# A change to a kernel

A Trainium2 kernel in raw Bass. Each change is traced through the code before it is run; then its result is given, and at the end why.

## The inputs

From the reference program:

~~~python
kernel_name = 'mk_gnn_preln_d1_gnn_r8_98e71b'
_drawn_inputs = setup_inputs
def setup_inputs(seed: int=0):
    np.random.seed(seed)
    _w = jnp.asarray
    def _rec_inputs():
        import jax
        import jax.numpy as jnp
        _gk = jax.random.key(seed)
        x = -0.0005121 + 1.001 * jax.random.normal(jax.random.fold_in(_gk, 1), (12500, 64), jnp.float32)
        _s = jax.random.randint(jax.random.fold_in(_gk, 2), (100000,), 0, 12500, jnp.int32)
        _d = jax.random.randint(jax.random.fold_in(_gk, 3), (100000,), 0, 12500, jnp.int32)
        _loop = jnp.arange(12500, dtype=jnp.int32)
        src = jnp.concatenate([_s, _d, _loop])
        dst = jnp.concatenate([_d, _s, _loop])
        _o = jnp.argsort(dst, stable=True)
        src = src[_o]
        dst = dst[_o]
        edge_weight1 = jax.random.uniform(jax.random.fold_in(_gk, 12), (212500, 1), jnp.float32, 0.0, 0.999999)
        return (x, src, dst, edge_weight1)
    x, src, dst, edge_weight1 = _rec_inputs()
    def _L0_gnn_setup():
        import jax, jax.numpy as jnp
        import numpy as np
        N_NODES = 6250
        N_EDGES = 100000
        NODE_NF = 64
        HIDDEN_NF = 128
        def _linear_params(key, fan_in, fan_out):
            kw, kb = jax.random.split(key)
            bound = 1.0 / np.sqrt(fan_in)
            W = jax.random.uniform(kw, (fan_in, fan_out), minval=-bound, maxval=bound, dtype=jnp.float32)
            b = jax.random.uniform(kb, (fan_out,), minval=-bound, maxval=bound, dtype=jnp.float32)
            return (W, b)
        key = jax.random.key(seed)
        ks = jax.random.split(key, 8)
        h = jax.random.normal(ks[0], (N_NODES, NODE_NF), dtype=jnp.float32)
        row = jax.random.randint(ks[1], (N_EDGES,), 0, N_NODES)
        col = jax.random.randint(ks[2], (N_EDGES,), 0, N_NODES)
        dist = jax.random.uniform(ks[3], (N_EDGES, 1), dtype=jnp.float32)
        eW1, eb1 = _linear_params(ks[4], 2 * NODE_NF + 1, HIDDEN_NF)
        eW2, eb2 = _linear_params(ks[5], HIDDEN_NF, HIDDEN_NF)
        nW1, nb1 = _linear_params(ks[6], HIDDEN_NF + NODE_NF, HIDDEN_NF)
        nW2, nb2 = _linear_params(ks[7], HIDDEN_NF, NODE_NF)
        return {'h': h, 'row': row, 'col': col, 'dist': dist, 'eW1': eW1, 'eb1': eb1, 'eW2': eW2, 'eb2': eb2, 'nW1': nW1, 'nb1': nb1, 'nW2': nW2, 'nb2': nb2}
    _L0_gnn_all = _L0_gnn_setup()
    _L0_gnn_in = {k: v for k, v in _L0_gnn_all.items() if k in ('eW1', 'eb1', 'eW2', 'eb2', 'nW1', 'nb1', 'nW2', 'nb2')}
    del _L0_gnn_all
    return {'x': x, 'src': src, 'dst': dst, 'edge_weight1': edge_weight1, 'L0_gnn_eW1': _L0_gnn_in['eW1'], 'L0_gnn_eb1': _L0_gnn_in['eb1'], 'L0_gnn_eW2': _L0_gnn_in['eW2'], 'L0_gnn_eb2': _L0_gnn_in['eb2'], 'L0_gnn_nW1': _L0_gnn_in['nW1'], 'L0_gnn_nb1': _L0_gnn_in['nb1'], 'L0_gnn_nW2': _L0_gnn_in['nW2'], 'L0_gnn_nb2': _L0_gnn_in['nb2']}
def setup_inputs(seed=0):
    import zlib
    import numpy as np
    out = dict(_drawn_inputs(seed))
    spreads = {}
    factors = {'edge_weight1': 43.543, 'L0_gnn_eb1': 2.706, 'L0_gnn_nb1': 4.602}
    for name, (base, spread) in spreads.items():
        noise = np.random.default_rng([zlib.crc32(name.encode()), seed]).standard_normal(out[name].shape)
        drawn = base * np.exp(spread * noise) if base else spread * noise
        out[name] = jnp.asarray(drawn.astype(out[name].dtype))
    for name, factor in factors.items():
        out[name] = (out[name] * factor).astype(out[name].dtype)
    return out
~~~

## The kernel

This version passes the check below. Parts that the changes do not touch are left out, as marked.

~~~python
import concourse.bass as bass
from concourse import mybir
from contextlib import ExitStack
N, NF, HF = 12500, 64, 128
E = 212500
P = 128
NB = (N + P - 1) // P
NPAD = NB * P
LAST = N - (NB - 1) * P
NBIN = NB + 1
C = 1664
LASTC = E - (P - 1) * C
GC = 4
SC = 32
NS = C // SC
LR = 3
R = 1 << LR
CHB = ((SC * P + NBIN * (R - 1)) // R + NBIN + P - 1) // P
CH = CHB * P
CW = CHB * R
U = 4
# ... lines 22 to 31 left out
POSB = 13
ND = 24 - POSB
HC = SC // 2
def ge(eng, sem, val):
    if not isinstance(val, int) or val > 0:
        eng.wait_ge(sem, val)
def gnn(nc, x, src, dst, ew, eW1, eb1, eW2, eb2, nW1, nb1, nW2, nb2, out):
# ... lines 39 to 46 left out
    with ExitStack() as ctx:
# ... lines 48 to 51 left out
        iof = sb("iof", [P, P], fp32)
        iob = sb("iob", [P, P], bf16)
        pidx = sb("pidx", [P, 1], fp32)
        identf = sb("identf", [P, P], fp32)
# ... lines 56 to 59 left out
        LD = sb("LD", [P, ND, P], bf16)
        Um = sb("Um", [P, P], bf16)
        NMI = sb("NMI", [P, P], bf16)
        onesf = sb("onesf", [P, P], fp32)
# ... lines 64 to 83 left out
        VAL = part(0, 2 * C).rearrange("p (c w) -> p c w", w=2)
        SRC = part(2 * C, C).bitcast(i32)
        DST = part(3 * C, C).bitcast(i32)
        AO = [part(2 * C + k * GC * P, GC * P).rearrange("p (c a) -> p c a", a=P) for k in range(4)]
        o1 = 2 * C + 4 * GC * P
        BV = [part(o1, 16 * CW)]
        assert o1 + 16 * CW <= 4 * C
        o1 = 4 * C
        OHB = [part(o1 + k * 8 * CW, 8 * CW).rearrange("p (c b) -> p c b", b=CW) for k in range(2)]
        o1 += 16 * CW
        T32 = part(o1, C).bitcast(i32)
# ... lines 95 to 97 left out
        REC = [part(o1 + k * CW * 4, CW * 4) for k in range(4)]
# ... lines 99 to 105 left out
        BKN, LO = (P3all[:, a * C:(a + 1) * C] for a in (2, 3))
        NH = C // HC
        NQC = 4
        QC = C // NQC
        NF1 = NH // 8
        o1 = 4 * C
# ... lines 112 to 114 left out
        OB = [t[:, HD * QC:].rearrange("p (l c) -> p l c", c=QC) for t in PLN]
# ... lines 116 to 130 left out
        IO4 = sb("IO4", [P, NBIN, 4], bf16)
        GA = sb("GA", [P, 4 * U * HF], fp32)
        used = [0]
        def ga(shape, dt):
            o, used[0] = used[0], used[0] + shape[1]
# ... lines 136 to 142 stand in the diff
        lbR = ga([P, 2 * NS], fp32)
        gA = [ga([P, NS], fp32) for j in range(2)]
        dl = ga([P, NS], fp32)
        dd = ga([P, NS], fp32)
        dd3 = sb("dd3", [P, NS, 3], bf16)
        dsum = sb("dsum", [P, CHB], fp32)
        SI = ga([P, NS], fp32)
        IDX = [ga([P, CHB], i32) for k in range(4)]
        cl = ga([P, 8], fp32)
# ... lines 152 to 158 stand in the diff
        i2 = ga([P, 2 * SC], i32)
        i3 = ga([P, 2 * SC], i32)
        pki = ga([P, CW], i32)
        shi = ga([P, CW], i32)
        CB = 7
        NCH = NB // CB
        XC = [sb(f"XC{j}", [P, CB, NF], fp32) for j in range(2)]
# ... lines 166 to 174 left out
        RB = [sb(f"RB{k}", [P, U, 4], fp32) for k in range(8)]
        IX = [sb(f"IX{k}", [P, U], i32) for k in range(8)]
        G = [GA[:, k * HF:(k + 1) * HF] for k in range(4 * U)]
# ... lines 178 to 189 left out
        o1 = CH + CHB
        def ed(cols):
# ... lines 192 to 194 left out
            return ED[:, o1 - cols:o1]
        SIDE = [ed(R * 4) for k in range(4)]
        XI, SJ, S1, AIX = ed(NS + 1), ed(NS), ed(NS), ed(NS).bitcast(i32)
        ee3 = ed(NS * 3 // 2).bitcast(bf16).rearrange("p (s k) -> p s k", k=3)
        lT = ed(NS)
        MM = ed(CH // 2 + 1).bitcast(bf16)
        MT = ed(256).bitcast(bf16)
        RS = RS + [ed(HF)]
        BV = BV + [ed(16 * CW), ED[:, 2816:2816 + 16 * CW]]
        BV = [t.rearrange("p (c v b) -> p c v b", v=2, b=CW) for t in BV]
        banks = [ctx.enter_context(nc.psum_tensor(f"bk{i}", [P, 512], fp32)) for i in range(8)]
        TPb = [banks[k][:, :].bitcast(bf16)[:, 0:512] for k in range(2)]
# ... lines 207 to 213 stand in the diff
        s_x = [sem(f"s_x{j}") for j in range(2)]
        s_hq = [sem(f"s_hq{j}") for j in range(2)]
        s_rec = [sem(f"s_rec{k}") for k in range(8)]
        s_g = [sem(f"s_g{k}") for k in range(4 * U)]
# ... lines 218 to 229 left out
        NU = 2 * SC // GC
        NR = NS // 2 * NU
        OFF = 2 * NU + 2
        NSLOT = NR + NU
        def step(t):
            a = t - t % 2 * (NU + 1)
            i = a // (2 * NU) * 2 + t % 2
            return (i, a % (2 * NU) // 2) if a >= 0 and i < NS // 2 else None
        when = {x: n for n, x in enumerate(x for x in map(step, range(NSLOT)) if x)}
# ... lines 239 to 254 stand in the diff
        full = (P - 1) * C
        def stage_out(e, q):
            e.wait_ge(s["ht"], 2 * (q + 1))
            e.dma_start(hT_d[:, q * CB * P:(q + 1) * CB * P], HT[q % 2][:, :]).then_inc(s_hq[q % 2], 16)
            if q == NCH - 1:
# ... lines 260 to 272 left out
        def _(e):
            e.wait_ge(s["ms"], 3)
            for t, a, sm in ((SRC, src, s["es"]), (DST, dst, s["ed"])):
                for r0, r1 in ((0, 112), (112, P - 1)):
                    e.dma_start(t[r0:r1, :], a[r0 * C:r1 * C].rearrange("(p c) -> p c", c=C)).then_inc(sm, 16)
                e.dma_start(t[P - 1:P, 0:LASTC], a[full:E].rearrange("(p c) -> p c", c=LASTC)).then_inc(sm, 16)
# ... lines 279 to 290 left out
            def load_x(t, c0, nb, sm):
                rows = x[c0 * P:min(N, (c0 + nb) * P), :]
                k = rows.shape[0] // P
                e.dma_start(t[:, 0:k, :], rows[0:k * P, :].rearrange("(b p) f -> p b f", p=P)).then_inc(sm, 16)
                if k < nb:
                    e.dma_start(t[0:LAST, k, :], rows[k * P:, :]).then_inc(sm, 16)
            def load_next(q):
                ge(e, s["xm"], q - 1)
                if q == NCH - 1:
                    e.wait_ge(s["ms"], 4)
                load_x(XC[q % 2], q * CB, CB, s_x[q % 2])
            def side(q):
                e.wait_ge(s[f"scat{q % 4}"], 16 * CHB * (q // 4 + 1))
                e.wait_ge(s["acc"], 16 * max(1, q - 2))
# ... lines 305 to 313 stand in the diff
                        stage_out(e, q - 1)
                q = (t - OFF - 23) // 8
                if (t - OFF - 23) % 8 == 0 and 0 <= q < NS:
                    side(q)
            for k in range(4):
                e.wait_ge(s[f"scat{k}"], 16 * CHB * (NS // 4))
            e.wait_ge(s["acc"], 16 * (NS + 1))
            rg = rows_d.rearrange("(g u p) w -> p g u w", p=P, u=U)
            def load_rec(i, k):
                g = i * 8 + k
                ge(e, s["st"], g - 7)
                ge(e, s["oh"], g - 7)
# ... lines 326 to 333 left out
            e.wait_ge(s["us"], 16 * NB)
# ... lines 335 to 354 left out
        def _(e):
            e.memset(SRC[:, LASTC:C], NB * P).then_inc(s["ms"], 1)
            e.memset(DST[:, LASTC:C], 0).then_inc(s["ms"], 1)
            e.memset(TWv[:, LASTC:C], 0.0).then_inc(s["ms"], 1)
            e.iota(iof[:, :], pattern=[[1, P]], base=0, channel_multiplier=0,
                   allow_small_or_imprecise_dtypes=True).then_inc(s["io"], 1)
            e.iota(pidx[:, :], pattern=[[0, 1]], base=0, channel_multiplier=1,
                   allow_small_or_imprecise_dtypes=True).then_inc(s["io"], 1)
            e.memset(ones[:, :], 1.0).then_inc(s["io"], 1)
            e.memset(onesf[:, :], 1.0).then_inc(s["io"], 1)
            e.memset(onef[:, :], 1.0).then_inc(s["io"], 1)
            iv = INI.rearrange("p (r w) -> p r w", w=4)
            e.memset(INI, 0).then_inc(s["cst"], 1)
            e.wait_ge(s["cst"], 1)
            e.iota(iv[:, :, 1:2], pattern=[[1, IR], [0, 1]], base=0, channel_multiplier=97,
                   allow_small_or_imprecise_dtypes=True).then_inc(s["ini"], 1)
            for t, pat, b0, cm in ((SI[:, :], [[CH, NS]], TRASH, 0), (DCI, [[P, CHB]], 0, 1),
# ... lines 372 to 377 stand in the diff
                ge(e, s["so"], v - 3)
                o = v % NU * GC
                e.tensor_scalar(AO[v % 4][:, 0, :], iof[:, :], AF[v // NU % 2][:, o:o + 1], None, ALU.is_equal)\
                 .then_inc(s["a0"], 1)
            def scatter(q, c):
                if c == 0:
                    e.wait_ge(s["rec"], q + 1)
# ... lines 385 to 391 stand in the diff
                e.wait_ge(s["ai"], 1)
                e.indirect_dma_start(rec_d, bass.IndirectOffsetOnAxis(ap=AIX[0:NB, 0:1], axis=0),
                                     SIDE[0][0:NB, :], None).then_inc(s["acc"], 16)
            def join(q):
                e.wait_ge(s[f"sd{q % 4}"], 16 * (q // 4 + 1))
# ... lines 397 to 410 stand in the diff
            e.wait_ge(s_hq[1], 32 * (NCH // 2) + 16)
            def gather(i, k):
                g = i * 8 + k
                for u in range(U):
                    if u == 0:
                        ge(e, s["z1"], g - 3)
                        e.wait_ge(s["ix"], g + 1)
# ... lines 418 to 427 left out
        def _(e):
            own = [0]
            def link(ins):
                own[0] += 1
                ins.then_inc(s_v, 1)
                e.wait_ge(s_v, own[0])
            def mark(ins):
                own[0] += 1
                ins.then_inc(s_v, 1)
                return own[0]
            e.wait_ge(s["io"], 5)
# ... lines 439 to 441 left out
            e.tensor_tensor(PICK, identf[0:4 * HD, 0:4 * HD], PICK, ALU.subtract).then_inc(s["pk"], 1)
# ... lines 443 to 447 left out
            for k in range(ND):
                ins = e.scalar_tensor_tensor(out=LD[:, k, :], in0=identf[:, :], scalar=float(1 << (POSB + k)),
                                             in1=Ls[:, :], op0=ALU.mult, op1=ALU.add)
            ins.then_inc(s["cm"], 1)
            e.wait_ge(s["es"], 48)
            for q in range(NQC):
                cs = slice(q * QC, (q + 1) * QC)
# ... lines 455 to 462 left out
                for b in range(16):
                    ins = e.tensor_scalar(OB[q % 2][:, b, :], LO[:, cs], float(b), None, ALU.is_equal)
                ins.then_inc(s["o1"], 1)
# ... lines 466 to 470 left out
            e.sem_inc(s["sp"], 1)
# ... lines 472 to 485 left out
            e.wait_ge(s["io"], 11)
            def onehot(b):
# ... lines 488 to 490 left out
                e.tensor_tensor(OH[i % 2][:, u:u + 2, :, :], iota_b, bk, ALU.is_equal).then_inc(s["o2"], 1)
            for b in range(LEAD):
                onehot(b)
            e.wait_ge(s["hc"], 1)
# ... lines 495 to 500 left out
            link(e.tensor_copy(XI[:, 1:NS + 1], nI[:, :]))
            link(e.scalar_tensor_tensor(out=ccT[:, :], in0=XI[:, 1:NS + 1], scalar=1.0, in1=XI[:, 0:NS],
                                        op0=ALU.add, op1=ALU.subtract))
            e.sem_inc(s["cc"], 1)
            link(e.scalar_tensor_tensor(out=lT, in0=XI[:, 0:NS], scalar=-float(R), in1=gA[1][:, :],
                                        op0=ALU.mult, op1=ALU.add))
            e.wait_ge(s["lb"], 1)
            link(e.tensor_copy(lbT[:, :], banks[3][:, 0:NS]))
            lb2 = lbR[:, :].rearrange("p (s j) -> p s j", j=2)
            link(e.scalar_tensor_tensor(out=lb2[:, :, 0], in0=lbT[:, :], scalar=float(R), in1=lT,
# ... lines 511 to 520 stand in the diff
                link(e.tensor_scalar(cl[:, 4:5], cli[:, :], cl[:, 1:2], None, ALU.mult))
                e.sem_inc(s["tl"], 1)
            def addresses():
                e.wait_ge(s["tb"], 1)
                link(e.tensor_copy(cl[:, 5:6], banks[4][:, 0:1]))
                link(e.tensor_tensor(cl[:, 6:7], cl[:, 5:6], cl[:, 4:5], ALU.add))
                link(e.tensor_scalar(cl[:, 5:6], cl[:, 5:6], float(CPT), None, ALU.mult))
                link(e.tensor_scalar(dd[:, :], XI[:, 0:NS], cl[:, 5:6], None, ALU.add))
                e.tensor_copy(AIX, dd[:, :]).then_inc(s["ai"], 1)
                link(e.tensor_tensor(dd[:, :], dd[:, :], lbT[:, :], ALU.subtract))
                link(e.tensor_scalar(dd[:, :], dd[:, :], cl[:, 1:2], None, ALU.mult))
                link(e.scalar_tensor_tensor(out=dl[:, :], in0=SI[:, :], scalar=cl[:, 2:3], in1=dd[:, :],
                                            op0=ALU.mult, op1=ALU.add))
                e.sem_inc(s["df"], 1)
# ... lines 535 to 539 left out
            def differences():
                e.wait_ge(s["df"], 2)
# ... lines 542 to 547 left out
            def ranks(i, u):
                e.wait_ge(s["p2"], when[i, u] + 1)
                e.tensor_reduce(POS[i % 2].rearrange("p (r u) -> p r u", u=NU)[:, :, u],
                                banks[i % 2][:, 0:4 * NBIN].rearrange("p (b r) -> p r b", r=4),
                                axis=AX.X, op=ALU.max).then_inc(s["tt"], 1)
            def places(i):
                k = i % 2
                e.wait_ge(s["tt"], when[i, NU - 1] + 1)
                link(e.tensor_copy(PI[:, :], POS[k][:, :]))
                e.tensor_scalar(i1[:, :], PI[:, :], LR, P - 1, ALU.arith_shift_right, ALU.bitwise_and)
                e.tensor_scalar(i2[:, :], PI[:, :], (1 << POSB) - (1 << (7 + LR)), 7, ALU.bitwise_and,
# ... lines 559 to 565 stand in the diff
                e.wait_ge(s["ps"], m // (NU // 2) + 1)
                link_m[m] = mark(e.tensor_tensor(
                    OHB[m % 2], iof[:, 0:CW].rearrange("p (a w) -> p a w", a=1).broadcast_to([P, 8, CW]),
                    BF[k][:, o:o + 8].rearrange("p (c w) -> p c w", w=1).broadcast_to([P, 8, CW]), ALU.is_equal))
# ... lines 570 to 580 stand in the diff
                 .then_inc(s["mm"], 1)
            def records(q):
                k = q % 4
                if q >= 4:
                    e.wait_ge(s[f"scat{k}"], 16 * CHB * (q // 4))
                rec = REC[k].rearrange("p (b w) -> p b w", w=4)
                z = banks[2 + q % 2]
                e.wait_ge(s["so"], 8 * (q + 1))
                m1 = mark(e.tensor_copy(pki[:, :], z[:, 0:CW]))
                e.wait_ge(s["dd"], q + 1)
                m0 = mark(e.tensor_reduce(dsum[:, :], banks[4][:, 0:3 * CHB].rearrange("p (m k) -> p m k", k=3),
                                          axis=AX.X, op=ALU.add))
                e.tensor_copy(rec[:, :, 2:3], z[:, CW:2 * CW].rearrange("p (b w) -> p b w", w=1))\
                 .then_inc(s["up"], 1)
# ... lines 595 to 597 left out
            def indexed(q):
                k = q % 4
                rec = REC[k].rearrange("p (b w) -> p b w", w=4)
                m0, m2 = marks[q]
                e.wait_ge(s_v, m0)
                e.scalar_tensor_tensor(out=IDX[k][:, :], in0=dsum[:, :], scalar=1.0, in1=DCI,
                                       op0=ALU.mult, op1=ALU.add).then_inc(s["dr"], 1)
# ... lines 605 to 608 left out
                e.tensor_copy(rec[:, :, 0:1], shi[:, :].rearrange("p (b w) -> p b w", w=1)).then_inc(s["rec"], 1)
            def tile_blocks(k, half):
                if half == 0:
                    if k:
                        link(e.tensor_scalar(cl[:, 6:7], cl[:, 6:7], -float(NG), None, ALU.add))
                    e.tensor_scalar(MT[0:NB, 0:NG], IOT[0:NB, :],
                                    cl[0:NB, 6:7], None, ALU.is_ge).then_inc(s["m"], 1)
                else:
                    e.wait_ge(s["mb"], k + 1)
                    link(e.tensor_scalar(BT[0:1, k * NG:(k + 1) * NG], banks[0][0:1, 0:NG],
                                         float(NB - 1), float(HF), ALU.min, ALU.mult))
# ... lines 620 to 642 stand in the diff
                B = q * CB + b
                e.wait_ge(s["qc"], B + 1)
                o = HF * B
                e.tensor_tensor(RS[B % 3][:, :], banks[5 + B % 2][:, 0:HF], P3[0][:, o:o + HF],
                                ALU.subtract).then_inc(s["r1"], 1)
            def rest2(q, b):
                B = q * CB + b
                o = HF * B
# ... lines 651 to 660 stand in the diff
                if t == 0:
                    block_tiles()
                elif t == 2:
                    addresses()
                elif t == 4:
# ... lines 666 to 685 stand in the diff
            cur = b2_bc
            for q in range(3):
                e.tensor_scalar(msk[:, q:q + 1], pidx[:, :], float(q), None, ALU.is_equal)
                link(e.tensor_copy(b2s[:, q, :], cur[:, :]))
# ... lines 690 to 692 left out
            for q in range(3):
                link(e.tensor_scalar(b2s[:, q, :], b2s[:, q, :], msk[:, q:q + 1], None, ALU.mult))
            link(e.tensor_tensor(b2s[:, 0, :], b2s[:, 0, :], b2s[:, 1, :], ALU.add))
            link(e.tensor_tensor(b2s[:, 0, :], b2s[:, 0, :], b2s[:, 2, :], ALU.add))
            link(e.tensor_copy(B2[:, :, :], b2s[:, 0:1, :].broadcast_to([P, U, HF])))
            link(e.memset(AGG[:, 0:OREC], 0.0))
            for k in range(4):
                e.wait_ge(s[f"scat{k}"], 16 * CHB * (NS // 4))
            e.memset(AGG[:, OREC:NPAD], 0.0).then_inc(s["ad"], 1)
            def build(g, k, n):
# ... lines 703 to 705 left out
                for u in range(U):
                    ins = e.tensor_scalar(OHb[k % 4][:, u, :], iob[:, :], RB[k][:, u, 0:1],
                                          None, ALU.is_equal)
                ins.then_inc(s["oh"], 1)
            def weigh(i, k):
                for u in range(U):
                    e.wait_ge(s_g[k % 4 * U + u], i * 32 + (k // 4 * 16 + 16))
                    ins = e.scalar_tensor_tensor(out=G[k % 4 * U + u], in0=c_bc[:, :],
                                                 scalar=RB[k][:, u, 2:3],
                                                 in1=G[k % 4 * U + u], op0=ALU.mult, op1=ALU.add)
                ins.then_inc(s["st"], 1)
            def add(g, k):
                e.wait_ge(s["ap"], g + 1)
                vs = blocks(g, mybir.EngineType.DVE)
                for u, v in enumerate(vs):
                    e.wait_ge(s["ad"], g * U + (u + 1))
                    e.tensor_tensor(AGG[:, ds(v, P)], banks[6 + k % 2][:, u * P:(u + 1) * P],
                                    AGG[:, ds(v, P)], ALU.add).then_inc(s["ad"], 1)
            def indices(k, n):
                e.wait_ge(s_rec[k], n * 16 + 16)
                e.tensor_copy(IX[k][:, :], RB[k][:, :, 1]).then_inc(s["ix"], 1)
# ... lines 727 to 752 left out
            def bias(q):
# ... lines 754 to 758 left out
                e.tensor_tensor(t, t, nb2_bc[0:rows, :].rearrange("p (a f) -> p a f", a=1).broadcast_to([rows, k, NF]),
                                ALU.add).then_inc(s["fb"], 1)
            def hidden(c):
# ... lines 762 to 765 left out
                e.tensor_tensor(u, banks[c % 4][:, 0:w], u, ALU.add).then_inc(s["fa"], 1)
            def finish(c):
                t, rows = chunk(c)
                e.wait_ge(s["fu"], c + 1)
                e.wait_ge(s["fb"], c // QC3 + 1)
                e.tensor_tensor(t, banks[4 + c % 3][0:rows, 0:4 * NF], t, ALU.add).then_inc(s["fo"], 1)
# ... lines 772 to 779 left out
        def _(e):
            e.wait_ge(s["io"], 5)
            def warm():
                e.matmul(banks[7][:, :], ones[:, :],
                         ones[:, :].rearrange("p (a b) -> p a b", a=1).broadcast_to([P, 4, P]), start=True, stop=True)
# ... lines 785 to 787 left out
            def tally(h):
                q, f = h // (NH // NQC), h // 8
                if h % (NH // NQC) == 0:
                    e.wait_ge(s["o1"], q + 1)
# ... lines 792 to 799 left out
                if h % 8 == 7:
                    last.then_inc(s["f1"], 1)
                elif h % (NH // NQC) == NH // NQC - 1:
                    last.then_inc(s["oq"], 1)
            def pick(f):
                e.wait_ge(s["sm"], f + 1)
# ... lines 806 to 810 left out
                last.then_inc(s["rr"], 1)
            e.wait_ge(s["pk"], 1)
# ... lines 813 to 817 left out
            e.wait_ge(s["cs"], NF1)
            e.wait_ge(s["sp"], 1)
            for l in range(16):
                last = e.matmul(banks[2][:, 0:NH], SPREAD[:, l, :], CNT[:, :, l], start=(l == 0), stop=(l == 15))
            last.then_inc(s["hc"], 1)
            e.wait_ge(s["cc"], 1)
            e.matmul(banks[3][:, 0:NS], Lf[:, :], ccT[:, :], start=True, stop=True).then_inc(s["lb"], 1)
            e.wait_ge(s["cm"], 1)
            def ladder(i, u):
                z = banks[i % 2][:, 0:4 * NBIN]
                oh = OH[i % 2].rearrange("p u b r -> p u (b r)")
                e.wait_ge(s["o2"], 8 * i + u // 2 + 1)
# ... lines 830 to 838 stand in the diff
                    e.matmul(z, Um[:, :], oh[:, u - 1, :], start=False, stop=False, skip_group_check=True)
                e.matmul(z, LD[:, min(u, ND - 1), :], oh[:, u, :], start=False, stop=(u == NU - 1), skip_group_check=True)\
                 .then_inc(s["p2"], 1)
            def place(v):
                q = v // 8
                if v % 8 == 0:
                    ge(e, s["up"], q - 1)
# ... lines 846 to 851 stand in the diff
                                    BV[v // 2 % 3][:, v % 2 * GC + k, :, :].rearrange("p v b -> p (v b)"),
                                    start=(v % 8 == 0 and k == 0), stop=(v % 8 == 7 and k == GC - 1))
                last.then_inc(s["so"], 1)
            def chunks(q, half):
                if half == 0:
                    e.wait_ge(s["mm"], q + 1)
                    ge(e, s["dr"], q)
                for m in range(half * (CHB // 2), CHB if half else CHB // 2):
                    z = banks[4][:, 3 * m:3 * m + 3]
                    e.matmul(z, MM[0:NBIN, 2 + m * P:2 + (m + 1) * P], dd3[0:NBIN, q, :], start=True, stop=False)
                    last = e.matmul(z, MM[0:NBIN, 1 + m * P:1 + (m + 1) * P], ee3[0:NBIN, q, :],
                                    start=False, stop=True)
                if half:
                    last.then_inc(s["dd"], 1)
            def flip(q, hb):
                if hb == 0:
                    e.wait_ge(s["w"], 16 * 11)
                    e.wait_ge(s["h"], q + 1)
                    ge(e, s["r1"], CB * q)
                    ge(e, s["qc"], CB * q)
                else:
                    e.wait_ge(s["ht"], 2 * q + 1)
                for b in range(4 * hb, min(CB, 4 * hb + 4)):
                    last = e.matmul(banks[5][0:NF, (b - 4 * hb) * P:(b - 4 * hb + 1) * P],
                                    H[q % 2][:, b, :], identf[:, :], start=True, stop=True)
                last.then_inc(s["t1"] if hb else s["hd"], 1)
            def pq(q, b):
                B = q * CB + b
                e.wait_ge(s["ht"], 2 * (q + 1))
                ge(e, s["r1"], B - 1)
# ... lines 882 to 889 stand in the diff
                if t == 1:
                    e.wait_ge(s["tl"], 1)
                    e.matmul(banks[4][:, 0:1], Lf[:, :], cl[:, 4:5], start=True, stop=True).then_inc(s["tb"], 1)
                if t < OFF and step(t):
                    warm()
                    if t <= NU:
                        warm()
                if t == 3:
                    e.wait_ge(s["df"], 1)
                    e.matmul(banks[3][:, 0:NS], DM[:, :], dl[:, :], start=True, stop=True).then_inc(s["df"], 1)
# ... lines 900 to 908 stand in the diff
                    k = (t - NSLOT - 1) // 3
                    e.wait_ge(s["m"], k + 1)
                    e.matmul(banks[0][0:1, 0:NG], ones[0:NB, 0:1],
                             MT[0:NB, 0:NG],
                             start=True, stop=True).then_inc(s["mb"], 1)
                for f, q, b in node.get(t, ()):
                    f(q, b)
            def mA(g, k):
                e.wait_ge(s["oh"], g + 1)
                ge(e, s["oT"], g - 1)
# ... lines 919 to 953 left out
            e.wait_ge(s["bt"], 4)
            def node_part(i):
                e.wait_ge(s["hl"], i * 16 + 16)
                ge(e, s["uc"], i)
                e.matmul(banks[0][:, 256:256 + P], nW1a[:, :], HU, start=True, stop=True).then_inc(s["um"], 1)
            for k in range(4):
                if k == 2:
                    e.wait_ge(s["uc"], 1)
# ... lines 962 to 969 left out
            for lo, hi in ((1, NB), (NB, NG // 4)):
                with e.Fori(lo, hi) as i:
                    for k in range(4):
                        g = i * 4 + k
                        if k == 2 and hi == NB:
                            e.wait_ge(s["uc"], i + 1)
# ... lines 976 to 1010 left out
        def _(e):
            e.wait_ge(s["ms"], 3)
            e.wait_ge(s["es"], 48)
            ewf = ew.rearrange("n a -> (n a)")
            for r0, r1 in ((0, 112), (112, P - 1)):
                e.dma_start(TWv[r0:r1, :], ewf[r0 * C:r1 * C].rearrange("(p c) -> p c", c=C)).then_inc(s["edc"], 16)
            e.dma_start(TWv[P - 1:P, 0:LASTC], ewf[full:E].rearrange("(p c) -> p c", c=LASTC)).then_inc(s["edc"], 16)
            def sums(f):
                e.wait_ge(s["f1"], f + 1)
                ge(e, s["rr"], f - 1)
                e.activation(SUMS[f % 2], banks[(0, 1, 3, 5, 6, 7)[f % 6]][0:4 * HD, :], ACT.Copy).then_inc(s["sm"], 1)
            def cnt(f):
# ... lines 1023 to 1046 stand in the diff
                e.wait_ge(s["var"], q + 1)
                e.activation(st[:, 3, :], st[:, 2, :], ACT.Sqrt).then_inc(s["rt"], 1)
            def tohT(q, hb):
                if hb == 0 and q >= 2:
                    e.wait_ge(s_hq[q % 2], 32 * (q // 2))
                e.wait_ge(s["t1"] if hb else s["hd"], q + 1)
                n = (4 - hb) * P
                if hb == 0:
                    n = 4 * P
                e.activation(HT[q % 2][:, hb * 512:hb * 512 + n], banks[5][0:NF, 0:n], ACT.Copy).then_inc(s["ht"], 1)
            def split1(q, b):
                B = q * CB + b
                o = HF * B
                e.wait_ge(s["pq"], B + 1)
                z = banks[5 + B % 2]
                e.activation(P3[0][:, o:o + HF], z[:, 0:HF], ACT.Copy)
                e.activation(QS[q % 2][:, b, :], z[:, HF:2 * HF], ACT.Copy).then_inc(s["qc"], 1)
            def split2(q, b):
                B = q * CB + b
# ... lines 1066 to 1085 stand in the diff
                    rowhot(v - 1)
                for f, q, b in node.get(t, ()):
                    f(q, b)
            def tcopy(g, k):
                e.wait_ge(s["tp"], g + 1)
                ge(e, s["z1"], g - 1)
                e.activation(OHT[k % 2], TPb[k % 2], ACT.Copy).then_inc(s["oT"], 1)
                ge(e, s["ap"], g - 3)
                e.activation(OHf[k], OHb[k], ACT.Copy).then_inc(s["of"], 1)
            def silu1(g, k):
                e.wait_ge(s["z1"], g + 1)
                ge(e, s["z2"], g - 1)
                e.activation(E1[k % 2], banks[2 + k % 2][:, :], ACT.Silu, bias=eb1c[:, :]).then_inc(s["e1"], 1)
# ... lines 1099 to 1102 left out
            def load_h(i):
                e.dma_start(HU, hT_d[:, ds(i * P, P)]).then_inc(s["hl"], 16)
            def node_part(i):
                e.wait_ge(s["um"], i + 1)
                ge(e, s["us"], i * 16)
                e.activation(US, banks[0][:, 256:256 + P], ACT.Copy).then_inc(s["uc"], 1)
                e.wait_ge(s["uc"], i + 1)
                e.dma_start(u_d[:, ds(i * P, P)], US).then_inc(s["us"], 16)
                load_h(i + 1)
            e.wait_ge(s["w"], 16 * 11)
            e.wait_ge(s_hq[0], 32 * (NCH // 2))
            e.wait_ge(s_hq[1], 32 * (NCH // 2) + 16)
# ... lines 1115 to 1136 left out
            e.wait_ge(s["hl"], 16 * (NB + 1))
            for c in range(NFC + 1):
                w = 512 if c < NFC else 4 * LASTF
                e.wait_ge(s["fa"], c + 1)
# ... lines 1141 to 1145 left out
def kernel(**inputs):
# ... lines 1147 to 1152 left out
    for name in _INS:
        a = _np.ascontiguousarray(inputs[name])
        arrays[f"in_{name}"] = a
        args.append(nc.dram_tensor(f"in_{name}", a.shape, _mybir.dt.from_np(a.dtype), kind="ExternalInput").ap())
# ... lines 1157 to 1159 left out
~~~

## The check

Each version is built for the chip and then run in the instruction-level simulator with its race detector on. The run must end, and the outputs must be finite and agree with the reference within bounds. A version can fail by a data race, a semaphore race, a deadlock, NaN or inf, wrong values, a read of memory that it has not written, or a refusal by the build. The simulator fills memory that was never written with NaN and refuses most reads of bytes that still belong to an earlier tile.

## Change 1, to the kernel above

~~~diff
--- before.py
+++ after.py
@@ -136,7 +136,6 @@
             assert used[0] <= 4 * U * HF
             t = GA[:, o:o + shape[1]]
             return t if dt == fp32 else t.bitcast(dt)
-        DG = ga([P, 4 * NBIN], fp32)
         nI = ga([P, NS], i32)
         ccT = ga([P, NS], fp32)
         lbT = ga([P, NS], fp32)
@@ -152,7 +151,6 @@
         cli = ga([P, 1], i32)
         POS = [ga([P, 2 * SC], fp32) for k in range(2)]
         AF = [ga([P, 2 * SC], fp32) for k in range(2)]
-        AFn = [ga([P, 2 * SC], fp32) for k in range(2)]
         BF = [ga([P, 2 * SC], fp32) for k in range(2)]
         PI = ga([P, 2 * SC], i32)
         i1 = ga([P, 2 * SC], i32)
@@ -207,7 +205,7 @@
         HU = HT[0][:, 0:P]
         US = QS[0][:, 0, :]
         XL = GA[:, 0:4 * NF]
-        names = ("hl um uc us fa es sp bt pk oq sm cs rr hc fb cst io w ms ed edc o1 f1 cc lb tl tb df dq m mb o2 p2 tt lbb bi cm vw ps bv ab a1 so mm dd dr up rec a0 ai sd0 sd1 sd2 sd3 acc ix "
+        names = ("hl um uc us fa es sp bt pk oq sm cs rr hc fb cst io w ms ed edc o1 f1 cc lb tl tb df dq m mb o2 p2 tt cm vw ps bv ab a1 so mm dd dr up rec a0 a2 vp vv ai sd0 sd1 sd2 sd3 acc ix "
                  "xm sq h t1 ht pq p1 r1 p2c p3 qc fin htd qd ini scat0 scat1 scat2 scat3 "
                  "gt oh st ad tp z1 z2 ap oT of e1 e2 zero var rt hd fz fu fo fd outs one").split()
         s = {n: sem("s_" + n) for n in names}
@@ -239,16 +237,19 @@
         def batch(b):
             return b // 8, b % 8 * 2
         LEAD = 2
+        LAG = 8
         def lone(v):
-            return v % 2 == 0
+            return v % 2 == 0 and v < NR - 2 * LAG
+        def taken(v):
+            return 2 if v >= NR - 2 * LAG else int(lone(v))
         def node_steps(parts):
             at = {}
             for q in range(NCH):
-                t0 = 24 + 30 * q
+                t0 = 18 + 30 * q
                 for name, off, f in parts:
                     if off is None:
                         for b in range(CB):
-                            at.setdefault(t0 + 12 + 3 * b + name, []).append((f, q, b))
+                            at.setdefault(t0 + 18 + 3 * b + name, []).append((f, q, b))
                     else:
                         at.setdefault(t0 + off, []).append((f, q, None))
             return at
@@ -305,9 +306,9 @@
                 e.dma_start(SIDE[q % 4][0:NB, :], rec_d[SIDE0 + q % 4 * P:SIDE0 + q % 4 * P + NB, :])\
                  .then_inc(s[f"sd{q % 4}"], 16)
             load_next(0)
-            for t in range(32, OFF + 8 * (NS + 2)):
-                q = (t - 32) // 30
-                if (t - 32) % 30 == 0 and q <= NCH:
+            for t in range(28, OFF + 8 * (NS + 2)):
+                q = (t - 28) // 30
+                if (t - 28) % 30 == 0 and q <= NCH:
                     if q + 1 < NCH:
                         load_next(q + 1)
                     if q:
@@ -372,6 +373,15 @@
                                    (SJ, [[0, NS // 4], [P, 4]], SIDE0, 1), (IOT, [[1, NG]], 0, 0), (IOJ, [[1, CH]], 0, 0), (IO4[:, :, :], [[1, NBIN], [0, 4]], 0, 0)):
                 e.iota(t, pattern=pat, base=b0, channel_multiplier=cm,
                        allow_small_or_imprecise_dtypes=True).then_inc(s["io"], 1)
+            e.wait_ge(s["es"], 48)
+            e.wait_ge(s["ed"], 48)
+            e.wait_ge(s["o1"], NQC)
+            e.tensor_scalar(T32, SRC, P - 1, 14, ALU.bitwise_and, ALU.logical_shift_left).then_inc(s["vp"], 1)
+            e.wait_ge(s["vp"], 1)
+            e.tensor_tensor(T32, T32, DST, ALU.add).then_inc(s["vp"], 1)
+            e.wait_ge(s["vp"], 2)
+            e.tensor_scalar(VAL[:, :, 0:1], T32.rearrange("p (c w) -> p c w", w=1), 16384.0, None, ALU.add)\
+             .then_inc(s["vv"], 1)
             e.wait_ge(s["zero"], 16 * 16)
             def rowhot(v):
                 e.wait_ge(s["ps"], v // NU + 1)
@@ -385,7 +395,7 @@
                     if q >= 4:
                         e.wait_ge(s[f"sd{q % 4}"], 16 * (q // 4))
                 else:
-                    e.wait_ge(s["a1"], min(NR, 8 * q + 11 + c))
+                    e.wait_ge(s["a1"], min(NR, 8 * q + 12 + c))
                 e.indirect_dma_start(rec_d, bass.IndirectOffsetOnAxis(ap=IDX[q % 4][:, c:c + 1], axis=0),
                                      REC[q % 4][:, c * R * 4:(c + 1) * R * 4], None).then_inc(s[f"scat{q % 4}"], 16)
             def clear():
@@ -397,14 +407,14 @@
                 e.wait_ge(s["acc"], 16 * (q + 1))
                 e.indirect_dma_start(rec_d, bass.IndirectOffsetOnAxis(ap=AIX[0:NB, q:q + 1], axis=0),
                                      SIDE[q % 4][0:NB, :], None, compute_op=ALU.add).then_inc(s["acc"], 16)
-            for v in range(-1, 8 * (NS + 2) + 4):
+            for v in range(-1, 8 * (NS + 2) + 5):
                 if v + 1 < NR and lone(v + 1):
                     rowhot(v + 1)
                 if v == 0:
                     clear()
-                if v % 8 == 3 and v >= 27:
+                if v % 8 == 4 and v >= 28:
                     join(v // 8 - 3)
-                for q, c in ((v // 8 - 1, v % 8 - 4), (v // 8 - 2, v % 8 + 4)):
+                for q, c in ((v // 8 - 1, v % 8 - 5), (v // 8 - 2, v % 8 + 3)):
                     if 0 <= q < NS and 0 <= c < CHB:
                         scatter(q, c)
             e.wait_ge(s_hq[0], 32 * (NCH // 2))
@@ -511,10 +521,6 @@
                                         op0=ALU.mult, op1=ALU.add))
             link(e.tensor_tensor(lb2[:, :, 1], lb2[:, :, 0], CN2[:, :, 0], ALU.add))
             e.sem_inc(s["dq"], 1)
-            e.wait_ge(s["ed"], 48)
-            link(e.tensor_scalar(T32, SRC, P - 1, 14, ALU.bitwise_and, ALU.logical_shift_left))
-            link(e.tensor_tensor(T32, T32, DST, ALU.add))
-            link(e.tensor_scalar(VAL[:, :, 0:1], T32.rearrange("p (c w) -> p c w", w=1), 16384.0, None, ALU.add))
             def block_tiles():
                 link(e.tensor_scalar(cli[:, :], XI[:, NS:NS + 1], float(CPT), None, ALU.add))
                 link(e.tensor_single_scalar(cli[:, :], cli[:, :], 7 - LR, op=ALU.arith_shift_right))
@@ -559,7 +565,6 @@
                                 ALU.arith_shift_right)
                 link(e.tensor_single_scalar(i3[:, :], PI[:, :], R - 1, op=ALU.bitwise_and))
                 e.tensor_copy(AF[k][:, :], i1[:, :])
-                e.tensor_scalar(AFn[k][:, :], i1[:, :], -1.0, None, ALU.mult)
                 e.tensor_tensor(BF[k][:, :], i2[:, :], i3[:, :], ALU.add).then_inc(s["ps"], 1)
             def colhot(m):
                 k, o = m // (NU // 2) % 2, m % (NU // 2) * 8
@@ -570,11 +575,20 @@
             def colval(m):
                 e.wait_ge(s_v, link_m[m])
                 e.wait_ge(s["vw"], 1)
+                e.wait_ge(s["vv"], 1)
                 ge(e, s["so"], 2 * (m - 2))
                 c = 8 * m
                 e.tensor_tensor(BV[m % 3], OHB[m % 2].rearrange("p c (v b) -> p c v b", v=1).broadcast_to([P, 8, 2, CW]),
                                 VAL[:, c:c + 8, :].rearrange("p c (v b) -> p c v b", b=1).broadcast_to([P, 8, 2, CW]),
                                 ALU.mult).then_inc(s["bv"], 1)
+            def rowhot(v):
+                e.wait_ge(s["ps"], v // NU + 1)
+                ge(e, s["so"], v - 3)
+                o = v % NU * GC
+                for k in range(2):
+                    ins = e.tensor_scalar(AO[v % 4][:, k, :], iof[:, :], AF[v // NU % 2][:, o + k:o + k + 1], None,
+                                          ALU.is_equal)
+                ins.then_inc(s["a2"], 1)
             def reached(q):
                 ge(e, s["dd"], q)
                 e.tensor_scalar(MM[0:NBIN, 2:CH + 2], IOJ[0:NBIN, :], lbT[0:NBIN, q:q + 1], None, ALU.is_ge)\
@@ -620,23 +634,28 @@
                     e.sem_inc(s["bt"], 1)
             def bc(t):
                 return t.rearrange("p (b f) -> p b f", f=1).broadcast_to([P, CB, NF])
-            def norm1(q, _):
+            def mean(q, _):
                 X = XC[q % 2]
                 nx = sum(16 * (1 + (r == NCH - 1)) for r in range(q % 2, q + 1, 2))
                 e.wait_ge(s_x[q % 2], nx)
                 link(e.tensor_reduce(st[:, 0, :], X[:, :, :], axis=AX.X, op=ALU.add))
                 link(e.tensor_scalar(st[:, 1, :], st[:, 0, :], 1.0 / NF, None, ALU.mult))
+            def centre(q, _):
+                X = XC[q % 2]
                 link(e.tensor_tensor(XM[:, :, :], X[:, :, :], bc(st[:, 1, :]), ALU.subtract))
                 e.sem_inc(s["xm"], 1)
                 if q == NCH - 3:
                     e.memset(X[:, CB - 1, :], 0.0).then_inc(s["ms"], 1)
+            def squares(q, _):
                 link(e.tensor_tensor(SQ[:, :, :], XM[:, :, :], XM[:, :, :], ALU.mult))
+            def variance(q, _):
                 link(e.tensor_reduce(st[:, 2, :], SQ[:, :, :], axis=AX.X, op=ALU.add))
                 e.tensor_scalar(st[:, 2, :], st[:, 2, :], 1.0 / NF, EPS, ALU.mult, ALU.add).then_inc(s["var"], 1)
-            def norm2(q, _):
+            def scaled(q, _):
                 e.wait_ge(s["rt"], q + 1)
                 link(e.reciprocal(st[:, 3, :], st[:, 3, :]))
                 link(e.tensor_tensor(XM[:, :, :], XM[:, :, :], bc(st[:, 3, :]), ALU.mult))
+            def relu(q, _):
                 ge(e, s["t1"], q - 1)
                 e.tensor_scalar(H[q % 2][:, :, :], XM[:, :, :], 0.0, None, ALU.max).then_inc(s["h"], 1)
             def rest1(q, b):
@@ -651,10 +670,11 @@
                 e.wait_ge(s["p2c"], B + 1)
                 e.tensor_tensor(P3[2][:, o:o + HF], RS[B % 3][:, :],
                                 P3[1][:, o:o + HF], ALU.subtract).then_inc(s["p3"], 1)
-            node = node_steps(((0, 0, norm1), (0, 4, norm2), (4, None, rest1), (8, None, rest2)))
+            node = node_steps(((0, 1, mean), (0, 3, centre), (0, 5, squares), (0, 7, variance), (0, 9, scaled), (0, 11, relu),
+                               (4, None, rest1), (8, None, rest2)))
             link_m, marks = {}, {}
             e.wait_ge(s["zero"], 16 * 16)
-            for t in range(NR + OFF + 4):
+            for t in range(NR + OFF + 5):
                 v = t - OFF
                 if t < NSLOT and step(t):
                     ranks(*step(t))
@@ -666,20 +686,23 @@
                     differences()
                 if t % 2 == 0 and t // 2 + LEAD < 4 * NS:
                     onehot(t // 2 + LEAD)
-                if t < NSLOT and step(t) and step(t)[1] == NU - 1:
-                    places(step(t)[0])
+                for x in (t - 1, t) if t % 2 else ():
+                    if x < NSLOT and step(x) and step(x)[1] == NU - 1:
+                        places(step(x)[0])
                 if v >= -2 and v % 2 == 0 and v + 2 < NR:
                     colval(v // 2 + 1)
                 if v >= -3 and v % 2 == 1 and v + 3 < NR:
                     colhot((v + 3) // 2)
-                if v >= 8 and v % 8 == 2:
+                if v >= 8 and v % 8 == 3:
                     records(v // 8 - 1)
-                if v >= 8 and v % 8 == 3:
+                if v >= 8 and v % 8 == 4:
                     indexed(v // 8 - 1)
                 if 0 <= v < NR and v % 8 == 1:
                     reached(v // 8)
                 if NSLOT < t <= NSLOT + 12 and (t - NSLOT - 1) % 3 < 2:
                     tile_blocks((t - NSLOT - 1) // 3, (t - NSLOT - 1) % 3)
+                if NR - 2 * LAG <= v + 1 < NR:
+                    rowhot(v + 1)
                 for f, q, b in node.get(t, ()):
                     f(q, b)
             e.wait_ge(s["w"], 16 * 11)
@@ -830,9 +853,11 @@
                 if u or i >= 2:
                     e.wait_ge(s["tt"], when[(i, u - 1) if u else (i - 2, NU - 1)] + 1)
                 if u == 0:
-                    e.wait_ge(s["lbb"], 4 * i + 4)
-                    e.matmul(z, onesf[:, :], DG[:, :],
-                             start=True, stop=False, skip_group_check=True).then_inc(s["bi"], 1)
+                    e.wait_ge(s["dq"], 1)
+                    for r in range(4):
+                        e.matmul(z.rearrange("p (b r) -> p r b", r=4)[:, r, :],
+                                 lbR[:, 4 * i + r:4 * i + r + 1].broadcast_to([P, P]), identf[:, 0:NBIN],
+                                 start=True, stop=False, skip_group_check=True)
                 else:
                     if u >= ND:
                         e.matmul(z, NMI[:, :], oh[:, u - 1, :], start=False, stop=False, skip_group_check=True)
@@ -846,6 +871,8 @@
                 e.wait_ge(s["bv"], v // 2 + 1)
                 if lone(v):
                     e.wait_ge(s["a0"], v // 2 + 1)
+                elif taken(v):
+                    e.wait_ge(s["a2"], v - (NR - 2 * LAG) + 1)
                 e.wait_ge(s["a1"], v + 1)
                 for k in range(GC):
                     last = e.matmul(banks[2 + q % 2][:, 0:2 * CW], AO[v % 4][:, k, :],
@@ -882,8 +909,8 @@
                 ge(e, s["qc"], B - 1)
                 e.matmul(banks[5 + B % 2][:, 0:2 * HF], HT[q % 2][:, b * P:(b + 1) * P],
                          W1ab[:, :, :].rearrange("p a b -> p (a b)"), start=True, stop=True).then_inc(s["pq"], 1)
-            node = node_steps(((0, 6, lambda q, _: flip(q, 0)), (0, 9, lambda q, _: flip(q, 1)), (0, None, pq)))
-            for t in range(NR + OFF + 4):
+            node = node_steps(((0, 12, lambda q, _: flip(q, 0)), (0, 15, lambda q, _: flip(q, 1)), (0, None, pq)))
+            for t in range(NR + OFF + 5):
                 v = t - OFF
                 if t < NSLOT and step(t):
                     ladder(*step(t))
@@ -900,9 +927,6 @@
                 if 0 <= v - 2 < NR:
                     place(v - 2)
                     warm()
-                    if t >= NSLOT:
-                        warm()
-                        warm()
                 if 0 <= v < NR and v % 8 >= 6:
                     chunks(v // 8, v % 8 - 6)
                 if NSLOT < t <= NSLOT + 12 and (t - NSLOT - 1) % 3 == 0:
@@ -1023,24 +1047,18 @@
                 e.wait_ge(s["rr"], f + 1)
                 e.activation(CNT[:, 8 * f:8 * f + 8, :].rearrange("p s l -> p (s l)"), banks[4 - f % 2 * 2][0:HD, 0:P],
                              ACT.Copy).then_inc(s["cs"], 1)
-            def base(i):
-                e.wait_ge(s["dq"], 1)
-                ge(e, s["bi"], i)
-                for r in range(4):
-                    e.activation(DG[:, :].rearrange("p (b r) -> p b r", r=4)[:, :, r], identf[:, 0:NBIN], ACT.Copy,
-                                 scale=lbR[:, 4 * i + r:4 * i + r + 1]).then_inc(s["lbb"], 1)
             def away(v):
                 e.wait_ge(s["ps"], v // NU + 1)
                 ge(e, s["a1"], v - 1)
                 o = v % NU * GC
-                for k in range(lone(v), GC):
+                for k in range(taken(v), GC):
                     ins = e.activation(AB[v % 2][:, k, :], iof[:, :], ACT.Abs,
-                                       bias=AFn[v // NU % 2][:, o + k:o + k + 1])
+                                       scale=-1.0, bias=AF[v // NU % 2][:, o + k:o + k + 1])
                 ins.then_inc(s["ab"], 1)
             def rowhot(v):
                 e.wait_ge(s["ab"], v + 1)
                 ge(e, s["so"], v - 3)
-                k = int(lone(v))
+                k = taken(v)
                 e.activation(AO[v % 4][:, k:GC, :], AB[v % 2][:, k:GC, :], ACT.Relu, scale=-1.0, bias=onesf[:, 0:1])\
                  .then_inc(s["a1"], 1)
             def root(q, _):
@@ -1066,20 +1084,17 @@
                 o = HF * B
                 e.wait_ge(s["r1"], B + 1)
                 e.activation(P3[1][:, o:o + HF], RS[B % 3][:, :], ACT.Copy).then_inc(s["p2c"], 1)
-            node = node_steps(((0, 2, root), (0, 8, lambda q, _: tohT(q, 0)), (0, 11, lambda q, _: tohT(q, 1)),
+            node = node_steps(((0, 8, root), (0, 14, lambda q, _: tohT(q, 0)), (0, 17, lambda q, _: tohT(q, 1)),
                                (2, None, split1), (7, None, split2)))
             for f in range(NF1):
                 sums(f)
                 if f:
                     cnt(f - 1)
             cnt(NF1 - 1)
-            base(0)
             e.wait_ge(s["edc"], 48)
             e.activation(VAL[:, :, 1:2], TWv.rearrange("p (c w) -> p c w", w=1), ACT.Copy).then_inc(s["vw"], 1)
-            for t in range(NR + OFF + 4):
+            for t in range(NR + OFF + 5):
                 v = t - OFF
-                if t % NU == NU - 6 and t < NR - NU:
-                    base(t // NU + 1)
                 if 0 <= v < NR:
                     away(v)
                 if 0 <= v - 1 < NR:
~~~

### Trace

**Step 1. Hunks in order.**
- `DG` and `AFn` leave `GA`, so `ga` shrinks by 396+128 columns.
- Names: `lbb`, `bi` go; `a2`, `vp`, `vv` come.
- `LAG = 8`: `lone` stops at NR-16, new `taken`. `node_steps` bases move.
- Sync: the loop's start and its `load_next`/`stage_out` trigger go from 32 to 28.
- GpSimd: the three instructions forming `T32` and `VAL[:, :, 0:1]` arrive from VectorE, with `vp` and `vv`. The `a1` threshold, join slot and scatter slots move by one.
- VectorE: `AFn` write dropped, `colval` waits `vv`, new `rowhot` with `a2`, `norm1`/`norm2` split into six, `places` moved to odd t, `records`/`indexed` one slot later.
- TensorE: `ladder` seeds banks 0/1 with four matmuls in place of one; `place` waits `a2`; warm-ups dropped.
- ScalarE: `base` removed; `away` uses scale=-1 with `AF`.

**Step 2. Constants.** CHB = ((4096+693)//8+99+127)//128 = 6, CW = 48, NBIN = 99, NS = 52, NU = 16, NR = 416, OFF = 34, NSLOT = 432.

**Step 3. Removed names.** `lbb` and `bi` were used by `base` and the old `ladder`; both uses are gone in the diff. `DG` was written by `base` and read by `ladder`; both gone. `away` computes |AF - iof|, equal to |iof - AFn's negative|. Nothing printed still names them.

**Step 4. `taken` and `a2`.** v = 400..415 gives `taken` = 2. VectorE `rowhot(v+1)` runs for v+1 = 400..415, one `a2` each on its second instruction. `place(400)` waits a2>=1, `place(415)` waits 16. ScalarE fills k = 2,3. Below 400, `a0` reaches 200, and `place(398)` asks 398//2+1 = 200. VectorE `rowhot(400)` waits so>=397 at t=433, where TensorE runs `place(397)`, giving 398, before anything needing a2. No cycle appears there. Both VectorE instructions write disjoint k, and completion of the second follows the first on a FIFO engine.

**Step 5. Slots at the loop ends.** `records(51)` is at v = 419 and `indexed(51)` at v = 420, t = 454; the range NR+OFF+5 = 455 includes it. GpSimd scatter(51,5) needs v//8 = 53, v%8 = 2, v = 426; join(51) is v = 436, and the range ends at 437. The `a1` threshold for q=51,c=0 is min(416, 420) = 416, reachable. Node chunk q=13: t0 = 408, last offset 18+18+8 gives t = 452 < 455.

**Step 6. `places` on odd t.** `step(30)` = (0,15), so `places(0)` runs at t = 31, ahead of `colhot(0)` at v = -3, t = 31. `step(47)` = (1,15) gives places(1) at 47. The final slot 431 is odd, so nothing is lost. POS[0] is rewritten by `ranks(2,0)` at t = 32, behind places(0) on the same engine, and `places` begins with a linked copy out of POS. Closed by that `link`.

**Step 7. Node chain.** Mean 1, centre 3, squares 5, variance 7, root 8 (ScalarE), scaled 9, relu 11, flip 12, tohT 14, flip 15, tohT 17, pq from 18. Each consumer still waits on `var`, `rt`, `h`, `hd`, `ht`, `t1`. `st[:, 1, :]` and XM pass between the pieces behind `link`. The first x chunk is loaded by `load_next(0)` before the sync loop. Acyclic as far as printed.

**Step 8. VAL on GpSimd.** Does anyone overwrite SRC or DST early? `SRC = part(2 * C, C)` is columns 3328..4992; AO starts at `2 * C`, so AO[0] is 3328..3840. GpSimd's first instruction reads SRC. Formerly VectorE read SRC before its own `ps`, so `away` and `rowhot` on ScalarE followed. Now `ps` = 1 comes from places(0) at t = 31, while VectorE first waits `vv` in colval(0) at t = 32. ScalarE `rowhot(0)` waits `ab` only, and `ge(e, s["so"], v - 3)` is void for v = 0..3. `vv` is named in `colval` alone. VectorE's `io` wait of 11 counts increments made before the GpSimd reads. So ScalarE's write of AO[0][:, 1:4] has no printed order behind the GpSimd read of SRC. In time the read is far earlier: it needs only `es`, `ed`, `o1`, whereas AO[0] follows sixteen ladder slots. This is a possible race, depending on how the detector judges. Whether T32 also meets tally's operands rests on left-out lines (PLN, part).

**Step 9. VAL arithmetic.** T32 at most 127·16384+12544, below 2^24, so exact. VectorE and ScalarE halves of VAL differ in w, and colval waits both `vw` and `vv`. As to 32-bit bitwise operations on GpSimd, the Trainium skill does not say.

**Step 10. `ladder` seed, operands.** For u == 0, r = 0..3: lhsT `lbR[:, 4 * i + r:...].broadcast_to([P, P])`, rhs `identf[:, 0:NBIN]`. Output [m, b] = lbR[b], the same values DG gave by ones times diagonal. Index maximum 4·25+3 = 103 < 104. `dq` orders lbR's writer. The write to z waits tt for (i-2, 15). Values are right for each matmul alone.

**Step 11. `ladder` seed, written bits.** All four carry `start=True` and all write the same bank, `banks[i % 2][:, 0:396]`, at columns 4b+r. The Trainium skill's PSUM page states that a matmul with first_mm clears the bits over the whole 2 KiB bank on the quadrants it writes, whichever bytes it writes, leaving data in place; a strided output sets bits only on the columns it addresses. By hand for i = 0:
- r=0: bits cleared, columns 0,4,..,392 set.
- r=1: all bits cleared, columns 1,5,.. set; r=0's bits gone.
- r=2: only 2,6,.. set.
- r=3: only 3,7,..,395 set.

Then `e.matmul(z, LD[:, min(u, ND - 1), :], oh[:, u, :], start=False, ...)` writes all 396 columns. Where bits are clear (r = 0,1,2) it overwrites, so the base lbR is lost; r = 3 alone accumulates. Is there anything that restores it? u = 1..15 only add ladder terms. `skip_group_check=True` silences the group check but changes no bits. The former single DG matmul covered all 396 columns with one start, so it had no such loss.

**Step 12. Effect.** `ranks` takes the max over bins of z and puts it in POS; `places` splits POS into AF, i2, i3. Without lbR, three of every four edges in each group get positions counted from zero in their bin instead of from the bin's base. Bins then collide in the same row and column of the chunk, so `place` sums several packed VAL entries in one cell. pki decodes wrong nodes, and the edge weights are wrong too. All numbers stay finite and the one-hots stay in range, so nothing stops the run in `place` itself. This holds for every i from 0 to 25.

**Step 13. Weighing.** The wait counts and loop ends trace clean. Two faults were found: the unordered SRC read against AO (possible, decided by detector judgement), and the four start=True matmuls that clear each other's bits (certain on every schedule). The forecast is wrong values, with a reported data race as the second possibility.

Verdict before the run: it gives wrong values (chance of passing: 22 in 100).

### Result

The version was refused by the build.

~~~text
AssertionError: tensor_scalar on nc.gpsimd: op0=bitwise_and and op1=logical_shift_left must each be one of bypass, add, subtract, mult, max, min, is_equal, is_gt, is_ge, is_le, is_lt, the Pool engine's TENSOR_SCALAR op set (neuron-cc: NCC_IXCG966 "Instruction engine check failed (Pool)"; a bit-vector op pair is a Vector-engine-only form there, NCC_IBIR766). not_equal and the bit-vector ops run on nc.vector.tensor_scalar; divide, pow, mod and abs_max on neither engine's tensor_scalar
  line 1173, in kernel: gnn(nc, *args, out)
  line 355, in gnn: @block.gpsimd
  line 379, in _: e.tensor_scalar(T32, SRC, P - 1, 14, ALU.bitwise_and, ALU.logical_shift_left).then_inc(s["vp"], 1)
~~~

## Trying a fix

The message refuses `e.tensor_scalar(T32, SRC, P - 1, 14, ALU.bitwise_and, ALU.logical_shift_left)` on `nc.gpsimd`: neither op is in the Pool set. Change 1 moved it off VectorE. Only this mask and shift must return there; the two additions may stay on GpSimd. Directly after `dq`, its old place, VectorE reads SRC before any `ps`, which orders the AO writes behind that read. GpSimd then needs `vp` before adding DST. AO[3] covers columns 4864 to 5376 and DST starts at 4992, so ScalarE's `rowhot(3)` needs `vv` too; step 8 found only the SRC half. Step 11's fault is mended as well: with only r = 0 starting, the other three strided seeds meet clear bits and overwrite, leaving all 396 columns set for the ladder.

~~~diff
--- before.py
+++ after.py
@@ -374,8 +374,5 @@
                 e.iota(t, pattern=pat, base=b0, channel_multiplier=cm,
                        allow_small_or_imprecise_dtypes=True).then_inc(s["io"], 1)
-            e.wait_ge(s["es"], 48)
             e.wait_ge(s["ed"], 48)
-            e.wait_ge(s["o1"], NQC)
-            e.tensor_scalar(T32, SRC, P - 1, 14, ALU.bitwise_and, ALU.logical_shift_left).then_inc(s["vp"], 1)
             e.wait_ge(s["vp"], 1)
             e.tensor_tensor(T32, T32, DST, ALU.add).then_inc(s["vp"], 1)
@@ -522,4 +519,5 @@
             link(e.tensor_tensor(lb2[:, :, 1], lb2[:, :, 0], CN2[:, :, 0], ALU.add))
             e.sem_inc(s["dq"], 1)
+            e.tensor_scalar(T32, SRC, P - 1, 14, ALU.bitwise_and, ALU.logical_shift_left).then_inc(s["vp"], 1)
             def block_tiles():
                 link(e.tensor_scalar(cli[:, :], XI[:, NS:NS + 1], float(CPT), None, ALU.add))
@@ -858,5 +856,5 @@
                         e.matmul(z.rearrange("p (b r) -> p r b", r=4)[:, r, :],
                                  lbR[:, 4 * i + r:4 * i + r + 1].broadcast_to([P, P]), identf[:, 0:NBIN],
-                                 start=True, stop=False, skip_group_check=True)
+                                 start=(r == 0), stop=False, skip_group_check=True)
                 else:
                     if u >= ND:
@@ -1094,4 +1092,5 @@
             e.wait_ge(s["edc"], 48)
             e.activation(VAL[:, :, 1:2], TWv.rearrange("p (c w) -> p c w", w=1), ACT.Copy).then_inc(s["vw"], 1)
+            e.wait_ge(s["vv"], 1)
             for t in range(NR + OFF + 5):
                 v = t - OFF
~~~

The bit-vector pair runs on VectorE, and GpSimd keeps only additions, which the Pool set allows. `vp` reaches 1 from VectorE and 2 from GpSimd; the new ScalarE wait comes after `cs` and `vw`, so no cycle closes. The seeds now leave every base in place. The remaining risks are the build's view of a broadcast stationary operand, left-out buffers beside T32, and another retimed wait. A pass is more likely than not. Chance of passing: 72 in 100.

The patched version passed the check.

The run confirms that the refusal is gone and that the patched version, not run on a chip, passes. It cures the fault: the mask and shift run on VectorE, and the additions stay on GpSimd. What it gives up is that part of the move. The ScalarE wait for `vv` precedes the whole loop, though among the ScalarE writes whose buffers are printed only that of `AO[3]` in `rowhot(3)` needs it; where `AB` and some other buffers lie stands in left-out lines. That wait was never tested alone, so it is not proven.

## Why change 1 failed

The rule that decides the case comes from the message: each ALU op of a `tensor_scalar` on GpSimd must be in the Pool engine's op set, and the bit-vector ops are not in it; they run on VectorE. Before the change all three instructions forming the first half of `VAL` stood in the VectorE block, ahead of its own `ps`. That place kept the pair legal, and `ps` also ordered every write of `AO` behind the reads of `SRC` and `DST`.

On a chip. The build refuses this version, so no program exists and nothing reaches a chip.

The trace in hindsight. Step 9 met the deciding line, left 32-bit bitwise operations on GpSimd open, and let the op pair pass. It also calls the first half of `VAL` VectorE's, though in this version GpSimd writes it. The printed hint was the code itself: every printed bitwise or shift instruction of the passing kernel stands in the VectorE block, while the GpSimd `rowhot` uses only `ALU.is_equal`. The pair should have ranked as a possible refusal, which comes before any wrong value.

Step 5 has a slip without effect: in `scatter` the `a1` wait stands in the `else` of `if c == 0`, so q=51, c=0 waits on `rec`, and the capped 416 applies from c=1.

Step 8 left its race open and followed only `SRC` against AO[0]. In the patched version the read of `SRC` is back on VectorE ahead of `places`, while the read of `DST` stays on GpSimd and ScalarE waits for `vv`.

Steps 11 and 12 name a separate fault that fits the PSUM page's rule. No run showed it, since the failing version was never built and the patched version already had the lines changed. Step 13 called it certain without setting a build refusal above it.

To carry over. When an instruction moves to another engine, check each ALU op of it against that engine's op set before tracing order or values. A bitwise or shift op in either place of a `tensor_scalar` is refused on GpSimd.
